# A change to a kernel

A Trainium2 kernel in raw Bass. Each change is traced through the code before it is run; then its result is given, and at the end why.

## The inputs

From the reference program:

~~~python
kernel_name = 'mk_conv_preact_d4_conv_nhwc256_r4_08f536'
~~~

The reference program's inputs, by name, type and shape:

~~~text
x: float32 [8, 16, 16, 64]
L0_conv_weight: float32 [144, 16, 16]
L0_conv_bias: float32 [16, 16]
L0_conv_gamma: float32 [16]
L0_conv_beta: float32 [16]
L0_conv_alpha: float32 [1]
L1_conv_Wq: float32 [64, 64]
L1_conv_Wk: float32 [64, 64]
L1_conv_Wv: float32 [64, 64]
L1_conv_w_lr: float32 [64]
L1_conv_w_forget: float32 [64]
L1_conv_w_eta: float32 [64]
L1_conv_w1_0: float32 [64, 128]
L1_conv_w2_0: float32 [128, 64]
L1_conv_w1_1: float32 [64, 128]
L1_conv_w2_1: float32 [128, 64]
L2_conv_W_qkv: float32 [192, 64]
L3_conv_in_w: float32 [64, 192]
L3_conv_in_b: float32 [192]
L3_conv_out_w: float32 [64, 64]
L3_conv_out_b: float32 [64]
L3_conv_gamma: float32 [64]
L3_conv_beta: float32 [64]
~~~

## The kernel

This version passes the check below. Parts that the changes do not touch are left out, as marked.

~~~python
from contextlib import ExitStack
import numpy as np
import concourse.bass as bass
from concourse import mybir
F32 = mybir.dt.float32
BF16 = mybir.dt.bfloat16
ALU = mybir.AluOpType
ACT = mybir.ActivationFunctionType
AX_X = mybir.AxisListType.X
B, H, W, C = 8, 16, 16, 64
BH, J = 2, 4
HW = H * W
POS = J * HW
NT = 2 * POS
P = 128
E1 = 128
NS = H
TOK = B * W
NK = 9
PADW = H + 6
NHD = 8
BANK = 512
GEPS = 1e-5
GC = 0.044715
GS = float(np.sqrt(2.0 / np.pi))
FILL = 1
GRAD_SCALE = 2.0 / (W * C)
MAX_LR = 0.1
CONST_COLS = {}
def _const_layout():
    at = 0
    for name, width in (("ident", P), ("pair_half", P), ("sum16", P), ("ones64", P), ("dup64", P), ("head_sel", BH * NHD),
                        ("center_d", C), ("block_j", J), ("half_sel", 2 * P), ("tok_sel", J * P), ("gate_scale", 2),
                        ("eps", 1)):
        CONST_COLS[name] = (at, at + width)
        at += width
    return at
NCONST = _const_layout()
PARAM_COLS = {}
def _param_layout():
    at = 0
    for name, width in (("conv_bias", 2), ("conv_gamma", 2), ("conv_beta", 2), ("conv_alpha", 1), ("wk", P), ("wv", P),
                        ("wq", P), ("gates", 6), ("mats_e", 3 * C), ("w1_0", E1), ("mats_d", 2 * E1), ("attn_q", P),
                        ("attn_k", P), ("attn_v", P), ("scan_w", 3 * P), ("scan_b", 3), ("out_w", P), ("out_b", 1),
                        ("ln_gamma", 1), ("ln_beta", 1)):
        PARAM_COLS[name] = (at, at + width)
        at += width
    return at
NPARAM = _param_layout()
def conv_attn_scan_kernel(nc, xs_d, band_d, const_d, param_d, out_d):
    ctx = ExitStack()
    with ctx:
        def sb(name, shape):
            return ctx.enter_context(nc.sbuf_tensor(name, shape, F32))
        sems = {}
        def sem(name):
            if name not in sems:
                sems[name] = ctx.enter_context(nc.semaphore(name))
            return sems[name]
        ps = ctx.enter_context(nc.psum_tensor("ps", [P, 8, BANK], F32))
        psf = ps[:, :, :].rearrange("p b n -> p (b n)")
        const = sb("const_sb", [P, NCONST])
        param = sb("param_sb", [P, NPARAM])
        def cst(name, rows=P):
            a, b = CONST_COLS[name]
            return const[0:rows, a:b]
        def par(name):
            a, b = PARAM_COLS[name]
            return param[:, a:b]
        ident = cst("ident")
        def carve(arena):
            at = [0]
            def take(*dims):
                n = int(np.prod(dims))
                flat = arena[:, at[0]:at[0] + n]
                at[0] += n
                if len(dims) == 1:
                    return flat
                names = "abc"[:len(dims)]
                return flat.rearrange(f"p ({' '.join(names)}) -> p {' '.join(names)}", **dict(zip(names, dims)))
            return take
# ... lines 82 to 109 left out
        vbd = sb("vbd", [P, NS * TOK])
        ktok = sb("ktok", [P, NS * P])
        gates = sb("gates", [6, POS])
# ... lines 113 to 118 left out
        keep_now = sb("keep_now", [P, 12])
        lrn = sb("lrn", [P, NS])
        lrh = sb("lrh", [P, NS])
        we = mem_cols(3, 8 * C)
        w10 = mem_cols(J * E1)
        wd = mem_cols(3, J * E1)
# ... lines 125 to 128 left out
        act_u = sb("act_u", [P, 2, P])
# ... lines 130 to 136 left out
        z_g = sb("z_g", [P, 2, P])
        h1bd = sb("h1bd", [P, P])
        h1mv = sb("h1mv", [P, P])
        rbd = sb("rbd", [P, P])
        dhbd = sb("dhbd", [P, P])
        dz = sb("dz", [P, 2, P])
        u_tok = sb("u_tok", [P, 2, P])
        dz_tok = sb("dz_tok", [P, 2, P])
        k_fbd = mem_cols(BANK)
        h1_fbd = mem_cols(BANK)
        r_fbd = mem_cols(BANK)
        dh_fbd = mem_cols(BANK)
# ... lines 149 to 165 left out
        SW, SH = B * W, H * W
# ... lines 167 to 184 left out
        def seq_w(buf, lo, hi):
            return buf[:, :].rearrange("p (b w s) -> p b s w", b=B, w=W)[:, lo:hi, 1:H + 1, :]
        def seq_h(buf, lo, hi):
            return buf[:, :].rearrange("p (h w s) -> p s h w", h=H, w=W)[:, 1 + lo:1 + hi, :, :]
        def bhw(ap, n=B):
            return ap.rearrange("p (b h w) -> p b h w", b=n, h=H)
        def halves(buf_cols, b2):
            return buf_cols.rearrange("p (j g w) -> p j g w", j=J, g=BH)[64 * b2:64 * b2 + 64, :, b2, :]
        block = ctx.enter_context(nc.Block())
        @block.sync
        def _(sp):
            sp.dma_start(xs[:, :, :], xs_d).then_inc(sem("x_in"), 16)
            sp.dma_start(const[:, :], const_d).then_inc(sem("const_in"), 16)
            sp.dma_start(band[:, :], band_d).then_inc(sem("band_in"), 16)
            sp.dma_start(param[:, :], param_d).then_inc(sem("param_in"), 16)
            for q in range(2):
                sp.wait_ge(sem("xo_ready"), q + 1)
                sp.dma_start(out_d[:, q, :, :], xo[:, q, :, :]).then_inc(sem("out_done"), 16)
            sp.wait_ge(sem("out_done"), 32)
        @block.gpsimd
        def _(pool):
            pool.memset(inv512[:, :], 1.0 / 512.0).then_inc(sem("inv512_set"), 1)
            pool.memset(xpad[:, :, :, :], 0.0).then_inc(sem("xpad_zero"), 1)
            pool.memset(zero[:, :], 0.0).then_inc(sem("zero_set"), 1)
            pool.memset(kbd[:, :], 0.0).then_inc(sem("bd_zero"), 1)
            pool.memset(vbd[:, :], 0.0).then_inc(sem("bd_zero"), 1)
            pool.memset(h1bd[:, :], 0.0).then_inc(sem("bd_zero"), 1)
            pool.memset(rbd[:, :], 0.0).then_inc(sem("bd_zero"), 1)
            pool.memset(dhbd[:, :], 0.0).then_inc(sem("bd_zero"), 1)
            pool.memset(kpad[:, :, :, :], 0.0).then_inc(sem("kv_zero"), 1)
            pool.memset(vpad[:, :, :, :], 0.0).then_inc(sem("kv_zero"), 1)
            pool.wait_ge(sem("const_in"), 16)
            pool.wait_ge(sem("coef_ready"), 1)
            pool.wait_ge(sem("ktok_ready"), 1)
            with pool.Fori(0, NS) as t:
                pool.wait_ge(sem("g10"), t + 1)
                pool.wait_ge(sem("ktok_ready"), 1)
                pool.tensor_tensor(k_fbd[:, :].rearrange("p (j n) -> p j n", j=J),
                                   ktok[:, bass.ts(t, P)].unsqueeze(1).broadcast_to([P, J, P]),
                                   cst("block_j").unsqueeze(2).broadcast_to([P, J, P]), ALU.mult).then_inc(sem("k_fbd"), 1)
                pool.wait_ge(sem("h1_ready"), t + 1)
                pool.wait_ge(sem("v_ready"), 2)
                pool.tensor_tensor(h1mv[:, :], h1bd[:, :], vbd[:, bass.ts(t, P)], ALU.subtract).then_inc(sem("h1mv"), 1)
                pool.tensor_copy(keep_now[:, 0:8], keep_e[:, bass.ts(t, 8)]).then_inc(sem("keep_now"), 1)
                pool.tensor_copy(keep_now[:, 8:12], keep_d[:, bass.ts(t, J)]).then_inc(sem("keep_now"), 1)
                pool.wait_ge(sem("keep_now"), 2 * t + 2)
                for m, s in ((2, "w21_new"), (1, "w11_new"), (0, "w20_new")):
                    pool.wait_ge(sem(s), t + 1)
                    pool.tensor_tensor(qe[:, m, :].rearrange("p (b d) -> p b d", b=8),
                                       we[:, m, :].rearrange("p (b d) -> p b d", b=8),
                                       keep_now[:, 0:8].unsqueeze(2).broadcast_to([P, 8, C]),
                                       ALU.mult).then_inc(sem("q_e"), 1)
                pool.wait_ge(sem("w10_new"), t + 1)
                pool.tensor_tensor(q10[:, :].rearrange("p (j e) -> p j e", j=J), w10[:, :].rearrange("p (j e) -> p j e", j=J),
                                   keep_now[:, 8:12].unsqueeze(2).broadcast_to([P, J, E1]),
                                   ALU.mult).then_inc(sem("q_10"), 1)
            pool.wait_ge(sem("hf_done"), 2)
            for buf, n in ((lam_w, H), (in_w, H), (lam_h, B), (in_h, B)):
                pool.memset(buf[:, :].rearrange("p (n s) -> p n s", s=n + 1)[:, :, 0], 0.0).then_inc(sem("scan_zero"), 1)
        @block.scalar
        def _(act):
# ... lines 246 to 248 left out
            act.wait_ge(sem("gvar0"), 1)
            act.activation(gst[:, 3, :], gst[:, 2, :], ACT.Sqrt, bias=cst("eps")).then_inc(sem("gstd0"), 1)
            act.wait_ge(sem("cvar"), 1)
            act.activation(csm[:, 2, :], csm[:, 1, :], ACT.Sqrt, bias=cst("eps")).then_inc(sem("cstd"), 1)
            act.wait_ge(sem("caff"), 1)
            for m in range(2):
# ... lines 255 to 257 left out
            act.wait_ge(sem("x1_tp"), 1)
            act.activation(xc[:, :], psf[:, 2 * BANK:4 * BANK], ACT.Copy).then_inc(sem("x1_ready"), 1)
            act.wait_ge(sem("nvar"), 1)
            act.activation(nsm[:, 2, :], nsm[:, 1, :], ACT.Sqrt, bias=cst("eps")).then_inc(sem("nstd"), 1)
            for n, raw in ((0, kraw), (1, qraw)):
                act.wait_ge(sem("kq_done"), n + 1)
# ... lines 264 to 270 left out
            for b2 in range(BH):
                act.activation(vbd[:, :].rearrange("p (t j g w) -> p g t j w", t=NS, j=J, g=BH)[64 * b2:64 * b2 + 64, b2],
                               psf[64 * b2:64 * b2 + 64, 6 * BANK:8 * BANK].rearrange("p (j t w) -> p t j w", j=J, t=NS),
                               ACT.Copy).then_inc(sem("v_ready"), 1)
            act.wait_ge(sem("gate_done"), 1)
            act.activation(gates[:, :], psf[0:6, 0:POS], ACT.Sigmoid).then_inc(sem("gate_sig"), 1)
            act.preload_act_table_set("gelu_apprx_tanh_and_others")
            with act.Fori(0, NS) as t:
                def hidden(i, done, ready, kept):
                    act.wait_ge(sem(done), t + 1)
                    act.activation(act_u[:, i, :], ps[:, 4, P * i:P * i + P], ACT.Gelu_apprx_tanh).then_inc(sem(ready), 1)
                    act.activation(z_sq[:, i, :], ps[:, 4, P * i:P * i + P], ACT.Square)
                    act.activation(z_cp[:, i, :], ps[:, 4, P * i:P * i + P], ACT.Copy).then_inc(sem(kept), 1)
                def tanhs(i, y, th, t2):
                    act.wait_ge(sem(y), t + 1)
                    act.activation(z_t[:, i, :], z_y[:, i, :], ACT.Tanh, scale=GS * GC).then_inc(sem(th), 1)
                    act.wait_ge(sem(th), t + 1)
                    act.activation(z_t2[:, i, :], z_t[:, i, :], ACT.Square).then_inc(sem(t2), 1)
                def turned(m, bank, tp, cp):
                    act.wait_ge(sem(tp), t + 1)
                    act.activation(wd[:, m, :], ps[:, bank, :], ACT.Copy).then_inc(sem(cp), 1)
                def token_rows(out, col, tp, done):
                    act.wait_ge(sem(tp), t + 1)
                    act.activation(out, ps[:, 6, col:col + P], ACT.Copy).then_inc(sem(done), 1)
                hidden(0, "z0_done", "u0_ready", "z0_kept")
                token_rows(u_tok[:, 0, :], 0, "u0_tp", "u0_tok")
                tanhs(0, "y0", "tanh0", "t2_0")
                hidden(1, "z1_done", "u1_ready", "z1_kept")
                turned(0, 6, "w20_tp", "w20_d")
                token_rows(u_tok[:, 1, :], P, "u1_tp", "u1_tok")
                tanhs(1, "y1", "tanh1", "t2_1")
                token_rows(dz_tok[:, 1, :], 2 * P, "dz1_tp", "dz1_tok")
                token_rows(dz_tok[:, 0, :], 3 * P, "dz0_tp", "dz0_tok")
                turned(2, 6, "w21_tp", "w21_d")
                turned(1, 7, "w11_tp", "w11_d")
            act.wait_ge(sem("wm_tp"), 1)
            act.activation(w10m[:, :], ps[:, 4, 0:E1], ACT.Copy, scale=1.0 / B)
            act.activation(w11m[:, :], ps[:, 4, E1:2 * E1], ACT.Copy).then_inc(sem("wm_ready"), 1)
            for i in range(2):
                for n in range(4):
                    act.wait_ge(sem("zf_done"), 4 * i + n + 1)
                    act.activation(uf[:, n * BANK:(n + 1) * BANK], ps[:, n, :], ACT.Gelu_apprx_tanh).then_inc(sem("uf_ready"), 1)
            act.wait_ge(sem("nvar"), 2)
            act.activation(nsm[:, 2, :], nsm[:, 1, :], ACT.Sqrt, bias=cst("eps")).then_inc(sem("nstd"), 1)
            act.wait_ge(sem("aqkv_done"), 1)
            act.activation(aq[:, :], psf[:, 0:2 * BANK], ACT.Copy).then_inc(sem("aq_ready"), 1)
            act.wait_ge(sem("kv_zero"), 2)
            act.wait_ge(sem("aqkv_done"), 3)
            act.activation(vpad[:, :, 3:3 + H, 3:3 + W], bhw(psf[:, 4 * BANK:6 * BANK], J), ACT.Copy).then_inc(sem("av_ready"), 1)
            act.wait_ge(sem("sub_ready"), 1)
            act.activation(att[:, :, :], att[:, :, :], ACT.Exp, scale=float((C // NHD) ** -0.5)).then_inc(sem("exp_done"), 1)
            act.wait_ge(sem("att_ready"), 1)
            for n in range(NK):
                if n >= 2:
                    act.wait_ge(sem("att_tp"), n - 1)
                act.activation(attx[n % 2][:, :].rearrange("p (h d) -> p h d", d=C // NHD),
                               att[:, n, :].unsqueeze(2).broadcast_to([P, P, C // NHD]), ACT.Copy).then_inc(sem("attx_ready"), 1)
            act.wait_ge(sem("nvar"), 3)
            act.activation(nsm[:, 2, :], nsm[:, 1, :], ACT.Sqrt, bias=cst("eps")).then_inc(sem("nstd"), 1)
            act.wait_ge(sem("scan_zero"), 4)
            act.wait_ge(sem("nbias_set"), 1)
# ... lines 332 to 357 left out
        def _(dve):
            linked = [0]
            def link(ins):
                linked[0] += 1
                ins.then_inc(sem("dve_link"), 1)
                dve.wait_ge(sem("dve_link"), linked[0])
# ... lines 364 to 370 left out
            def group_cols(row):
                return gst[:, row, :].rearrange("p (b g) -> p b g", b=B).unsqueeze(3).broadcast_to([P, B, C // 2, 2])
# ... lines 373 to 388 left out
            link(dve.tensor_tensor(csm[:, 3, :], csm[:, 0, :], csm[:, 0, :], ALU.mult))
            dve.tensor_tensor(csm[:, 1, :], csm[:, 1, :], csm[:, 3, :], ALU.subtract).then_inc(sem("cvar"), 1)
            dve.wait_ge(sem("cstd"), 1)
            link(dve.reciprocal(csm[:, 2, :], csm[:, 2, :]))
# ... lines 393 to 396 left out
            dve.tensor_scalar(alpha_n[:, :], par("conv_alpha"), -1.0, None, ALU.mult)
            dve.tensor_scalar(csm[:, 6:8, :], csm[:, 4:6, :], -1.0, None, ALU.mult).then_inc(sem("caff"), 1)
            for m in range(2):
                dve.wait_ge(sem("relu"), m + 1)
# ... lines 401 to 403 left out
            def group_norm(n):
                for j in range(J):
                    dve.bn_stats(nst[:, j, :], xc[:, j * HW:(j + 1) * HW]).then_inc(sem("bn_part"), 1)
                dve.wait_ge(sem("bn_part"), J * (n + 1))
                for j in range(J):
                    last = dve.bn_aggr(nmv[:, j, :], nst[:, j, :])
                link(last)
                link(dve.tensor_tensor(nsm[:, 4, :], nmv[:, :, 0], nmv[:, :, 0], ALU.mult))
                dve.tensor_copy(nsm[:, 6, :], nmv[:, :, 0])
                dve.tensor_tensor(nsm[:, 7, :], nsm[:, 4, :], nmv[:, :, 1], ALU.add).then_inc(sem("npart"), 1)
                dve.wait_ge(sem("ngroup"), n + 1)
                link(dve.tensor_copy(nsm[:, 0:2, :], ps[:, 7, 0:2 * J].rearrange("p (s j) -> p s j", s=2)))
                link(dve.tensor_tensor(nsm[:, 3, :], nsm[:, 0, :], nsm[:, 0, :], ALU.mult))
                dve.tensor_tensor(nsm[:, 1, :], nsm[:, 1, :], nsm[:, 3, :], ALU.subtract).then_inc(sem("nvar"), 1)
                dve.wait_ge(sem("nstd"), n + 1)
                link(dve.reciprocal(nsm[:, 5, :], nsm[:, 2, :]))
                for j in range(J):
                    dve.tensor_scalar(xn[:, j * HW:(j + 1) * HW], xc[:, j * HW:(j + 1) * HW], nsm[:, 0, j:j + 1],
                                      nsm[:, 5, j:j + 1], ALU.subtract, ALU.mult).then_inc(sem("xn_ready"), 1)
            dve.wait_ge(sem("x1_ready"), 1)
            group_norm(0)
            for m, new, turned in ((0, "w20_new", None), (1, "w11_new", "w11_d"), (2, "w21_new", "w21_d")):
                dve.tensor_copy(we[:, m, :].rearrange("p (b d) -> p b d", b=8),
                                par("mats_e")[:, m * C:(m + 1) * C].unsqueeze(1).broadcast_to([P, 8, C])).then_inc(sem(new), 1)
                if turned:
                    dve.tensor_copy(wd[:, m, :].rearrange("p (j e) -> p j e", j=J),
                                    par("mats_d")[:, (m - 1) * E1:m * E1].unsqueeze(1).broadcast_to([P, J, E1]))\
                       .then_inc(sem(turned), 1)
            dve.tensor_copy(w10[:, :].rearrange("p (j e) -> p j e", j=J), par("w1_0").unsqueeze(1).broadcast_to([P, J, E1]))\
               .then_inc(sem("w10_new"), 1)
            for n in range(2):
# ... lines 435 to 458 left out
            dve.tensor_copy(lrn[:, :], ps[:, 7, 384:384 + NS])
            dve.tensor_scalar(lrh[:, :], ps[:, 7, 384:384 + NS], 0.5, None, ALU.mult).then_inc(sem("coef_ready"), 1)
            dve.wait_ge(sem("coef_ready"), 1)
            dve.wait_ge(sem("ktok_tp"), 1)
            dve.tensor_tensor(ktok[:, :].rearrange("p (t n) -> p t n", t=NS),
                              psf[:, 2 * BANK:6 * BANK].rearrange("p (t n) -> p t n", t=NS),
                              lrh[:, :].unsqueeze(2).broadcast_to([P, NS, P]), ALU.mult).then_inc(sem("ktok_ready"), 1)
            dve.wait_ge(sem("m_zero"), 3)
            dve.wait_ge(sem("g10"), 1)
            dve.wait_ge(sem("v_ready"), 2)
            with dve.Fori(0, NS) as t:
                def mom_scale(m, done):
                    if m < 3:
                        v = ps[:, m, :].rearrange("p (b d) -> p b d", b=8)
                        dve.tensor_tensor(v, v, eta_e[:, bass.ts(t, 8)].unsqueeze(2).broadcast_to([P, 8, C]), ALU.mult)\
                           .then_inc(sem(done), 1)
                    else:
                        v = ps[:, 3, :].rearrange("p (j e) -> p j e", j=J)
                        dve.tensor_tensor(v, v, eta_d[:, bass.ts(t, J)].unsqueeze(2).broadcast_to([P, J, E1]), ALU.mult)\
                           .then_inc(sem(done), 1)
                def arg(i, kept, y):
                    dve.wait_ge(sem(kept), t + 1)
                    dve.scalar_tensor_tensor(z_y[:, i, :], z_sq[:, i, :], 1.0 / GC, z_cp[:, i, :], ALU.add, ALU.mult)\
                       .then_inc(sem(y), 1)
                def slope(i, t2, s1, s2, g):
                    dve.wait_ge(sem(t2), t + 1)
                    dve.scalar_tensor_tensor(z_s1[:, i, :], z_t2[:, i, :], -1.0, z_cp[:, i, :], ALU.add, ALU.mult).then_inc(sem(s1), 1)
                    dve.wait_ge(sem(s1), t + 1)
                    dve.scalar_tensor_tensor(z_s2[:, i, :], z_sq[:, i, :], 1.0 / (3.0 * GC), z_s1[:, i, :], ALU.add, ALU.mult)\
                       .then_inc(sem(s2), 1)
                    dve.wait_ge(sem(s2), t + 1)
                    dve.scalar_tensor_tensor(z_g[:, i, :], z_s2[:, i, :], -3.0 * GC * GS, z_t[:, i, :], ALU.mult, ALU.add)\
                       .then_inc(sem(g), 1)
                def by_pair(out, col, tp, done, scale):
                    dve.wait_ge(sem(tp), t + 1)
                    dve.scalar_tensor_tensor(out[:, :].rearrange("p (j n) -> p j n", j=J),
                                             ps[:, 7, col:col + P].unsqueeze(1).broadcast_to([P, J, P]), scale,
                                             cst("block_j").unsqueeze(2).broadcast_to([P, J, P]), ALU.mult, ALU.mult)\
                       .then_inc(sem(done), 1)
                def updated(m, grad, q, q_at, done):
                    dve.wait_ge(sem(grad), t + (1 if m < 3 else 2))
                    dve.wait_ge(sem(q), q_at)
                    if m < 3:
                        dve.tensor_tensor(we[:, m, :], ps[:, m, :], qe[:, m, :], ALU.add).then_inc(sem(done), 1)
                    else:
                        dve.tensor_tensor(w10[:, :], ps[:, 3, :], q10[:, :], ALU.add).then_inc(sem(done), 1)
                mom_scale(2, "m21_scaled")
                mom_scale(1, "m11_scaled")
                dve.wait_ge(sem("h1_ps"), t + 1)
                for b2 in range(BH):
                    last = dve.tensor_tensor(halves(h1bd[:, :], b2), halves(ps[:, 5, 0:P], b2),
                                             halves(kbd[:, bass.ts(t, P)], b2), ALU.add)
                last.then_inc(sem("h1_ready"), 1)
                arg(0, "z0_kept", "y0")
                mom_scale(0, "m20_scaled")
                by_pair(h1_fbd, 0, "h1_tp", "h1_fbd", lrh[:, bass.ds(t, 1)])
                arg(1, "z1_kept", "y1")
                mom_scale(3, "m10_scaled")
                dve.wait_ge(sem("h1mv"), t + 1)
                dve.wait_ge(sem("h2_ps"), t + 1)
                for b2 in range(BH):
                    last = dve.tensor_tensor(halves(rbd[:, :], b2), halves(ps[:, 5, P:2 * P], b2), halves(h1mv[:, :], b2), ALU.add)
                last.then_inc(sem("r_ready"), 1)
                slope(1, "t2_1", "s1_1", "s2_1", "g_1")
                dve.wait_ge(sem("g_1"), t + 1)
                dve.wait_ge(sem("du1_done"), t + 1)
                dve.scalar_tensor_tensor(dz[:, 1, :], z_g[:, 1, :], 1.0, ps[:, 4, 2 * P:3 * P], ALU.add, ALU.mult).then_inc(sem("dz1_ready"), 1)
                by_pair(r_fbd, P, "r_tp", "r_fbd", lrn[:, bass.ds(t, 1)])
                dve.wait_ge(sem("r_ready"), t + 1)
                dve.wait_ge(sem("dh1_ps"), t + 1)
                for b2 in range(BH):
                    last = dve.scalar_tensor_tensor(halves(dhbd[:, :], b2), halves(ps[:, 5, 2 * P:3 * P], b2), 0.5,
                                                    halves(rbd[:, :], b2), ALU.mult, ALU.add)
                last.then_inc(sem("dh1_ready"), 1)
                slope(0, "t2_0", "s1_0", "s2_0", "g_0")
                dve.wait_ge(sem("g_0"), t + 1)
                dve.wait_ge(sem("du0_done"), t + 1)
                dve.scalar_tensor_tensor(dz[:, 0, :], z_g[:, 0, :], 1.0, ps[:, 4, 3 * P:4 * P], ALU.add, ALU.mult).then_inc(sem("dz0_ready"), 1)
                by_pair(dh_fbd, 2 * P, "dh1_tp", "dh_fbd", lrn[:, bass.ds(t, 1)])
                updated(2, "g21", "q_e", 3 * t + 1, "w21_new")
                updated(1, "g11", "q_e", 3 * t + 2, "w11_new")
                updated(3, "g10", "q_10", t + 1, "w10_new")
                updated(0, "g20", "q_e", 3 * t + 3, "w20_new")
            dve.wait_ge(sem("w10_new"), NS + 1)
            dve.wait_ge(sem("w20_new"), NS + 1)
            dve.tensor_reduce(wms[:, :, :], we[:, :, :].rearrange("p m (b d) -> p m d b", b=8), AX_X, ALU.add)
            link(dve.tensor_reduce(w10s[:, :], w10[:, :].rearrange("p (j e) -> p e j", j=J), AX_X, ALU.add))
            dve.tensor_scalar(w11s[:, :, :], wms[:, 1, :].unsqueeze(1).broadcast_to([P, 2, C]), 1.0 / B, None, ALU.mult)
            dve.tensor_scalar(wme[:, :, :], wms[:, :, :], 1.0 / B, None, ALU.mult).then_inc(sem("wm_sum"), 1)
            dve.wait_ge(sem("hf_done"), 1)
            link(dve.tensor_tensor(hf[:, :], psf[:, 4 * BANK:6 * BANK], qt[:, :], ALU.add))
# ... lines 550 to 559 left out
            def shifted(buf, n):
                dy, dx = 3 * (n // 3), 3 * (n % 3)
                return buf[:, :, dy:dy + H, dx:dx + W]
# ... lines 563 to 569 left out
            dve.tensor_tensor(att[:, :, :], s_all.rearrange("p (k n) -> p k n", k=NK),
                              mx[:, :].unsqueeze(1).broadcast_to([P, NK, P]), ALU.subtract).then_inc(sem("sub_ready"), 1)
            dve.wait_ge(sem("exp_done"), 1)
            link(dve.tensor_reduce(rs[:, :], att[:, :, :].rearrange("p k n -> p n k"), AX_X, ALU.add))
# ... lines 574 to 615 left out
        def _(pe):
# ... lines 617 to 643 left out
            def norm_group(n):
                pe.wait_ge(sem("npart"), n + 1)
                pe.matmul(ps[:, 7, 0:2 * J], cst("pair_half"), nsm[:, 6:8, :].rearrange("p s j -> p (s j)"), start=True, stop=True)\
                  .then_inc(sem("ngroup"), 1)
# ... lines 648 to 650 left out
            def project(bank, w, src):
                for n in range(2):
                    mm = pe.matmul(ps[:, bank + n, :], w, src[:, n * BANK:(n + 1) * BANK], start=True, stop=True)
                return mm
            project(0, par("wk"), xn).then_inc(sem("kq_done"), 1)
            project(2, par("wq"), xn).then_inc(sem("kq_done"), 1)
# ... lines 657 to 673 left out
            pe.wait_ge(sem("vals"), 1)
            pe.wait_ge(sem("v_ready"), 2)
            for i, gate in ((0, 2), (1, 1)):
                for b2 in range(BH):
# ... lines 678 to 692 left out
            with pe.Fori(0, NS) as t:
                def per_pair(bank, col, w, x):
                    for j in range(J):
                        mm = pe.matmul(ps[:, bank, col + 32 * j:col + 32 * j + 32], w[:, P * j:P * j + P],
                                       x[:, 32 * j:32 * j + 32], start=True, stop=True)
                    return mm
                def turn(bank, col, x):
                    return pe.transpose(ps[:, bank, col:col + P], x, ident)
                def turn_weights(bank, m):
                    for j in range(J):
                        mm = turn(bank, P * j, we[:, m, P * j:P * j + P])
                    return mm
                def keep_warm(bank):
                    for _ in range(FILL):
                        pe.matmul(ps[:, bank, :], zero_bf[:, 0:P], zero_bf[:, :], start=True, stop=True)
                keep_warm(4)
                pe.wait_ge(sem("w10_new"), t + 1)
                for j in range(J):
                    mm = pe.matmul(ps[:, 4, 32 * j:32 * j + 32], w10[:, P * j:P * j + P], kbd[:, bass.ds(t * P + 32 * j, 32)],
                                   start=True, stop=True)
                mm.then_inc(sem("z0_done"), 1)
                keep_warm(5)
                pe.wait_ge(sem("w20_new"), t + 1)
                pe.wait_ge(sem("u0_ready"), t + 1)
                per_pair(5, 0, we[:, 0, :], act_u[:, 0, :]).then_inc(sem("h1_ps"), 1)
                pe.wait_ge(sem("w21_d"), t + 1)
                turn(6, 0, act_u[:, 0, :]).then_inc(sem("u0_tp"), 1)
                pe.wait_ge(sem("z0_kept"), t + 1)
                keep_warm(4)
                pe.wait_ge(sem("w11_d"), t + 1)
                pe.wait_ge(sem("h1_ready"), t + 1)
                per_pair(4, P, wd[:, 1, :], h1bd).then_inc(sem("z1_done"), 1)
                turn(7, 0, h1bd[:, :]).then_inc(sem("h1_tp"), 1)
                pe.wait_ge(sem("u0_tok"), t + 1)
                turn_weights(6, 0).then_inc(sem("w20_tp"), 1)
                keep_warm(5)
                pe.wait_ge(sem("u1_ready"), t + 1)
                per_pair(5, P, we[:, 2, :], act_u[:, 1, :]).then_inc(sem("h2_ps"), 1)
                pe.wait_ge(sem("w20_d"), t + 1)
                turn(6, P, act_u[:, 1, :]).then_inc(sem("u1_tp"), 1)
                pe.wait_ge(sem("z1_kept"), t + 1)
                keep_warm(4)
                pe.wait_ge(sem("r_ready"), t + 1)
                per_pair(4, 2 * P, wd[:, 2, :], rbd).then_inc(sem("du1_done"), 1)
                pe.wait_ge(sem("h1_fbd"), t + 1)
                turn(7, P, rbd[:, :]).then_inc(sem("r_tp"), 1)
                keep_warm(5)
                pe.wait_ge(sem("dz1_ready"), t + 1)
                per_pair(5, 2 * P, we[:, 1, :], dz[:, 1, :]).then_inc(sem("dh1_ps"), 1)
                pe.wait_ge(sem("u1_tok"), t + 1)
                turn(6, 2 * P, dz[:, 1, :]).then_inc(sem("dz1_tp"), 1)
                pe.wait_ge(sem("m21_scaled"), t + 1)
                pe.wait_ge(sem("r_fbd"), t + 1)
                pe.matmul(ps[:, 2, :], u_tok[:, 1, :], r_fbd[:, :], start=False, stop=False, skip_group_check=True).then_inc(sem("g21"), 1)
                pe.wait_ge(sem("dh1_ready"), t + 1)
                per_pair(4, 3 * P, wd[:, 0, :], dhbd).then_inc(sem("du0_done"), 1)
                turn(7, 2 * P, dhbd[:, :]).then_inc(sem("dh1_tp"), 1)
                pe.wait_ge(sem("dz1_tok"), t + 1)
                pe.wait_ge(sem("m11_scaled"), t + 1)
                pe.matmul(ps[:, 1, :], dz_tok[:, 1, :], h1_fbd[:, :], start=False, stop=False, skip_group_check=True).then_inc(sem("g11"), 1)
                pe.wait_ge(sem("dz0_ready"), t + 1)
                turn(6, 3 * P, dz[:, 0, :]).then_inc(sem("dz0_tp"), 1)
                pe.wait_ge(sem("m10_scaled"), t + 1)
                pe.wait_ge(sem("k_fbd"), t + 1)
                pe.wait_ge(sem("dz0_tok"), t + 1)
                for j in range(J):
                    mm = pe.matmul(ps[:, 3, P * j:P * j + P], k_fbd[:, P * j:P * j + P], dz_tok[:, 0, :], start=False, stop=False,
                                   skip_group_check=True)
                mm.then_inc(sem("g10"), 1)
                pe.wait_ge(sem("m20_scaled"), t + 1)
                pe.wait_ge(sem("dh_fbd"), t + 1)
                pe.matmul(ps[:, 0, :], u_tok[:, 0, :], dh_fbd[:, :], start=False, stop=False, skip_group_check=True).then_inc(sem("g20"), 1)
                pe.wait_ge(sem("w21_new"), t + 2)
                turn_weights(6, 2).then_inc(sem("w21_tp"), 1)
                pe.wait_ge(sem("w11_new"), t + 2)
                turn_weights(7, 1).then_inc(sem("w11_tp"), 1)
            pe.wait_ge(sem("wm_sum"), 1)
            pe.matmul(ps[:, 4, 0:E1], cst("dup64"), w10s[:, :], start=True, stop=True)
            pe.transpose(ps[:, 4, E1:2 * E1], w11s[:, :, :].rearrange("p g d -> p (g d)"), ident).then_inc(sem("wm_tp"), 1)
            pe.wait_ge(sem("wm_ready"), 1)
            def up(w, src, i):
                for n in range(4):
                    bh, half = n // 2, n % 2
                    if i:
                        pe.wait_ge(sem("uf_ready"), 4 * i)
                    pe.matmul(ps[:, n, :], w[64 * bh:64 * bh + 64, :], src[64 * bh:64 * bh + 64, half * BANK:(half + 1) * BANK],
                              start=True, stop=True).then_inc(sem("zf_done"), 1)
            def down(w, bank, i):
                for n in range(4):
                    bh, half = n // 2, n % 2
                    pe.wait_ge(sem("uf_ready"), 4 * i + n + 1)
                    mm = pe.matmul(ps[64 * bh:64 * bh + 64, bank + half, :], w, uf[:, n * BANK:(n + 1) * BANK], start=True, stop=True)
                mm.then_inc(sem("hf_done"), 1)
# ... lines 786 to 791 left out
            pe.wait_ge(sem("xn_ready"), 2 * J)
            project(0, par("attn_q"), xn).then_inc(sem("aqkv_done"), 1)
            project(2, par("attn_k"), xn).then_inc(sem("aqkv_done"), 1)
            project(4, par("attn_v"), xn).then_inc(sem("aqkv_done"), 1)
            pe.wait_ge(sem("aq_ready"), 1)
            pe.wait_ge(sem("ak_ready"), 1)
# ... lines 798 to 803 left out
            def turn_att(n):
                if n >= 2:
                    pe.wait_ge(sem("pv_ready"), n - 1)
                a0 = (2 if n % 2 else 0) * BANK
                pe.wait_ge(sem("attx_ready"), n + 1)
                for i in range(8):
                    mm = pe.transpose(psf[:, a0 + i * P:a0 + (i + 1) * P], attx[n % 2][:, i * P:(i + 1) * P], ident)
                mm.then_inc(sem("att_tp"), 1)
# ... lines 812 to 851 left out
    def put(name, value):
        a, b = CONST_COLS[name]
        v = np.asarray(value, np.float32).reshape(-1, b - a)
        c[:v.shape[0], a:b] = v
# ... lines 856 to 865 left out
    half = np.zeros((6, 2, BH, 64), np.float32)
# ... lines 867 to 878 left out
def _block_diag(m):
    out = np.zeros((2 * m.shape[0], 2 * m.shape[1]), np.float32)
    out[:m.shape[0], :m.shape[1]] = m
    out[m.shape[0]:, m.shape[1]:] = m
    return out
def kernel(x, L0_conv_weight, L0_conv_bias, L0_conv_gamma, L0_conv_beta, L0_conv_alpha, L1_conv_Wq, L1_conv_Wk, L1_conv_Wv,
# ... lines 885 to 896 left out
    def put(name, value):
        a, b = PARAM_COLS[name]
        blk[:, a:b] = np.asarray(value).reshape(P, b - a)
    def rows16(v):
        return np.repeat(np.asarray(v).reshape(2, 8), 16, axis=1).T
    def twice(m):
        return np.concatenate([np.asarray(m)] * 2, axis=0)
    put("conv_bias", np.asarray(L0_conv_bias).reshape(2, P).T)
# ... lines 905 to 910 left out
    put("gates", _block_diag(np.stack([np.asarray(L1_conv_w_lr), np.asarray(L1_conv_w_forget), np.asarray(L1_conv_w_eta)], axis=1)))
    put("mats_e", np.concatenate([np.asarray(L1_conv_w2_0), np.asarray(L1_conv_w1_1).T, np.asarray(L1_conv_w2_1)], axis=1))
    put("w1_0", twice(L1_conv_w1_0))
    put("mats_d", twice(np.concatenate([np.asarray(L1_conv_w1_1), np.asarray(L1_conv_w2_1).T], axis=1)))
    wqkv = np.asarray(L2_conv_W_qkv).reshape(3, C, C)
    for n, name in enumerate(("attn_q", "attn_k", "attn_v")):
        put(name, _block_diag(wqkv[n].T))
# ... lines 918 to 928 left out
    args = [nc.dram_tensor(n, a.shape, F32, kind="ExternalInput").ap() for n, a in arrays.items()]
    out = nc.dram_tensor("out", (P, 2, J, P), F32, kind="ExternalOutput").ap()
# ... lines 931 to 935 left out
~~~

## The check

Each version is built for the chip and then run in the instruction-level simulator with its race detector on. The run must end, and the outputs must be finite and agree with the reference within bounds. A version can fail by a data race, a semaphore race, a deadlock, NaN or inf, wrong values, a read of memory that it has not written, or a refusal by the build. The simulator fills memory that was never written with NaN and refuses most reads of bytes that still belong to an earlier tile.

## Change 1, to the kernel above

~~~diff
--- before.py
+++ after.py
@@ -23,7 +23,7 @@
 GEPS = 1e-5
 GC = 0.044715
 GS = float(np.sqrt(2.0 / np.pi))
-FILL = 1
+FILL = (2, 0, 0, 2)
 GRAD_SCALE = 2.0 / (W * C)
 MAX_LR = 0.1
 CONST_COLS = {}
@@ -40,7 +40,7 @@
 def _param_layout():
     at = 0
     for name, width in (("conv_bias", 2), ("conv_gamma", 2), ("conv_beta", 2), ("conv_alpha", 1), ("wk", P), ("wv", P),
-                        ("wq", P), ("gates", 6), ("mats_e", 3 * C), ("w1_0", E1), ("mats_d", 2 * E1), ("attn_q", P),
+                        ("wq", P), ("gates", 6), ("mats_e", 3 * C), ("w1_0", E1), ("attn_q", P),
                         ("attn_k", P), ("attn_v", P), ("scan_w", 3 * P), ("scan_b", 3), ("out_w", P), ("out_b", 1),
                         ("ln_gamma", 1), ("ln_beta", 1)):
         PARAM_COLS[name] = (at, at + width)
@@ -137,6 +137,8 @@
         z_g = sb("z_g", [P, 2, P])
         h1bd = sb("h1bd", [P, P])
         h1mv = sb("h1mv", [P, P])
+        h1_tok = sb("h1_tok", [P, P])
+        spread_h1 = sb("spread_h1", [P, J])
         rbd = sb("rbd", [P, P])
         dhbd = sb("dhbd", [P, P])
         dz = sb("dz", [P, 2, P])
@@ -222,18 +224,27 @@
                 pool.tensor_tensor(k_fbd[:, :].rearrange("p (j n) -> p j n", j=J),
                                    ktok[:, bass.ts(t, P)].unsqueeze(1).broadcast_to([P, J, P]),
                                    cst("block_j").unsqueeze(2).broadcast_to([P, J, P]), ALU.mult).then_inc(sem("k_fbd"), 1)
-                pool.wait_ge(sem("h1_ready"), t + 1)
-                pool.wait_ge(sem("v_ready"), 2)
-                pool.tensor_tensor(h1mv[:, :], h1bd[:, :], vbd[:, bass.ts(t, P)], ALU.subtract).then_inc(sem("h1mv"), 1)
                 pool.tensor_copy(keep_now[:, 0:8], keep_e[:, bass.ts(t, 8)]).then_inc(sem("keep_now"), 1)
                 pool.tensor_copy(keep_now[:, 8:12], keep_d[:, bass.ts(t, J)]).then_inc(sem("keep_now"), 1)
-                pool.wait_ge(sem("keep_now"), 2 * t + 2)
-                for m, s in ((2, "w21_new"), (1, "w11_new"), (0, "w20_new")):
-                    pool.wait_ge(sem(s), t + 1)
+                pool.tensor_tensor(spread_h1[:, :], cst("block_j"), lrh[:, bass.ds(t, 1)].broadcast_to([P, J]),
+                                   ALU.mult).then_inc(sem("keep_now"), 1)
+                pool.wait_ge(sem("keep_now"), 3 * t + 3)
+                def kept_part(m, new):
+                    pool.wait_ge(sem(new), t + 1)
                     pool.tensor_tensor(qe[:, m, :].rearrange("p (b d) -> p b d", b=8),
                                        we[:, m, :].rearrange("p (b d) -> p b d", b=8),
                                        keep_now[:, 0:8].unsqueeze(2).broadcast_to([P, 8, C]),
                                        ALU.mult).then_inc(sem("q_e"), 1)
+                kept_part(2, "w21_new")
+                pool.wait_ge(sem("h1_ready"), t + 1)
+                pool.wait_ge(sem("v_ready"), 2)
+                pool.tensor_tensor(h1mv[:, :], h1bd[:, :], vbd[:, bass.ts(t, P)], ALU.subtract).then_inc(sem("h1mv"), 1)
+                kept_part(1, "w11_new")
+                kept_part(0, "w20_new")
+                pool.wait_ge(sem("h1_tok"), t + 1)
+                pool.tensor_tensor(h1_fbd[:, :].rearrange("p (j n) -> p j n", j=J),
+                                   h1_tok[:, :].unsqueeze(1).broadcast_to([P, J, P]),
+                                   spread_h1[:, :].unsqueeze(2).broadcast_to([P, J, P]), ALU.mult).then_inc(sem("h1_fbd"), 1)
                 pool.wait_ge(sem("w10_new"), t + 1)
                 pool.tensor_tensor(q10[:, :].rearrange("p (j e) -> p j e", j=J), w10[:, :].rearrange("p (j e) -> p j e", j=J),
                                    keep_now[:, 8:12].unsqueeze(2).broadcast_to([P, J, E1]),
@@ -289,20 +300,21 @@
                 def turned(m, bank, tp, cp):
                     act.wait_ge(sem(tp), t + 1)
                     act.activation(wd[:, m, :], ps[:, bank, :], ACT.Copy).then_inc(sem(cp), 1)
-                def token_rows(out, col, tp, done):
+                def token_rows(out, bank, col, tp, done):
                     act.wait_ge(sem(tp), t + 1)
-                    act.activation(out, ps[:, 6, col:col + P], ACT.Copy).then_inc(sem(done), 1)
+                    act.activation(out, ps[:, bank, col:col + P], ACT.Copy).then_inc(sem(done), 1)
                 hidden(0, "z0_done", "u0_ready", "z0_kept")
-                token_rows(u_tok[:, 0, :], 0, "u0_tp", "u0_tok")
+                turned(1, 7, "w11_tp", "w11_d")
+                token_rows(u_tok[:, 0, :], 6, 0, "u0_tp", "u0_tok")
                 tanhs(0, "y0", "tanh0", "t2_0")
                 hidden(1, "z1_done", "u1_ready", "z1_kept")
                 turned(0, 6, "w20_tp", "w20_d")
-                token_rows(u_tok[:, 1, :], P, "u1_tp", "u1_tok")
+                token_rows(h1_tok[:, :], 7, 0, "h1_tp", "h1_tok")
                 tanhs(1, "y1", "tanh1", "t2_1")
-                token_rows(dz_tok[:, 1, :], 2 * P, "dz1_tp", "dz1_tok")
-                token_rows(dz_tok[:, 0, :], 3 * P, "dz0_tp", "dz0_tok")
+                token_rows(u_tok[:, 1, :], 7, P, "u1_tp", "u1_tok")
                 turned(2, 6, "w21_tp", "w21_d")
-                turned(1, 7, "w11_tp", "w11_d")
+                token_rows(dz_tok[:, 1, :], 6, 2 * P, "dz1_tp", "dz1_tok")
+                token_rows(dz_tok[:, 0, :], 6, 3 * P, "dz0_tp", "dz0_tok")
             act.wait_ge(sem("wm_tp"), 1)
             act.activation(w10m[:, :], ps[:, 4, 0:E1], ACT.Copy, scale=1.0 / B)
             act.activation(w11m[:, :], ps[:, 4, E1:2 * E1], ACT.Copy).then_inc(sem("wm_ready"), 1)
@@ -422,13 +434,9 @@
                                       nsm[:, 5, j:j + 1], ALU.subtract, ALU.mult).then_inc(sem("xn_ready"), 1)
             dve.wait_ge(sem("x1_ready"), 1)
             group_norm(0)
-            for m, new, turned in ((0, "w20_new", None), (1, "w11_new", "w11_d"), (2, "w21_new", "w21_d")):
+            for m, new in ((0, "w20_new"), (1, "w11_new"), (2, "w21_new")):
                 dve.tensor_copy(we[:, m, :].rearrange("p (b d) -> p b d", b=8),
                                 par("mats_e")[:, m * C:(m + 1) * C].unsqueeze(1).broadcast_to([P, 8, C])).then_inc(sem(new), 1)
-                if turned:
-                    dve.tensor_copy(wd[:, m, :].rearrange("p (j e) -> p j e", j=J),
-                                    par("mats_d")[:, (m - 1) * E1:m * E1].unsqueeze(1).broadcast_to([P, J, E1]))\
-                       .then_inc(sem(turned), 1)
             dve.tensor_copy(w10[:, :].rearrange("p (j e) -> p j e", j=J), par("w1_0").unsqueeze(1).broadcast_to([P, J, E1]))\
                .then_inc(sem("w10_new"), 1)
             for n in range(2):
@@ -480,12 +488,14 @@
                     dve.wait_ge(sem(kept), t + 1)
                     dve.scalar_tensor_tensor(z_y[:, i, :], z_sq[:, i, :], 1.0 / GC, z_cp[:, i, :], ALU.add, ALU.mult)\
                        .then_inc(sem(y), 1)
-                def slope(i, t2, s1, s2, g):
+                def slope_1(i, t2, s1):
                     dve.wait_ge(sem(t2), t + 1)
                     dve.scalar_tensor_tensor(z_s1[:, i, :], z_t2[:, i, :], -1.0, z_cp[:, i, :], ALU.add, ALU.mult).then_inc(sem(s1), 1)
+                def slope_2(i, s1, s2):
                     dve.wait_ge(sem(s1), t + 1)
                     dve.scalar_tensor_tensor(z_s2[:, i, :], z_sq[:, i, :], 1.0 / (3.0 * GC), z_s1[:, i, :], ALU.add, ALU.mult)\
                        .then_inc(sem(s2), 1)
+                def slope_3(i, s2, g):
                     dve.wait_ge(sem(s2), t + 1)
                     dve.scalar_tensor_tensor(z_g[:, i, :], z_s2[:, i, :], -3.0 * GC * GS, z_t[:, i, :], ALU.mult, ALU.add)\
                        .then_inc(sem(g), 1)
@@ -511,34 +521,37 @@
                 last.then_inc(sem("h1_ready"), 1)
                 arg(0, "z0_kept", "y0")
                 mom_scale(0, "m20_scaled")
-                by_pair(h1_fbd, 0, "h1_tp", "h1_fbd", lrh[:, bass.ds(t, 1)])
+                mom_scale(3, "m10_scaled")
+                slope_1(0, "t2_0", "s1_0")
                 arg(1, "z1_kept", "y1")
-                mom_scale(3, "m10_scaled")
+                slope_2(0, "s1_0", "s2_0")
+                slope_3(0, "s2_0", "g_0")
                 dve.wait_ge(sem("h1mv"), t + 1)
                 dve.wait_ge(sem("h2_ps"), t + 1)
                 for b2 in range(BH):
                     last = dve.tensor_tensor(halves(rbd[:, :], b2), halves(ps[:, 5, P:2 * P], b2), halves(h1mv[:, :], b2), ALU.add)
                 last.then_inc(sem("r_ready"), 1)
-                slope(1, "t2_1", "s1_1", "s2_1", "g_1")
+                slope_1(1, "t2_1", "s1_1")
+                slope_2(1, "s1_1", "s2_1")
+                slope_3(1, "s2_1", "g_1")
                 dve.wait_ge(sem("g_1"), t + 1)
                 dve.wait_ge(sem("du1_done"), t + 1)
                 dve.scalar_tensor_tensor(dz[:, 1, :], z_g[:, 1, :], 1.0, ps[:, 4, 2 * P:3 * P], ALU.add, ALU.mult).then_inc(sem("dz1_ready"), 1)
-                by_pair(r_fbd, P, "r_tp", "r_fbd", lrn[:, bass.ds(t, 1)])
+                by_pair(r_fbd, 2 * P, "r_tp", "r_fbd", lrn[:, bass.ds(t, 1)])
                 dve.wait_ge(sem("r_ready"), t + 1)
                 dve.wait_ge(sem("dh1_ps"), t + 1)
                 for b2 in range(BH):
                     last = dve.scalar_tensor_tensor(halves(dhbd[:, :], b2), halves(ps[:, 5, 2 * P:3 * P], b2), 0.5,
                                                     halves(rbd[:, :], b2), ALU.mult, ALU.add)
                 last.then_inc(sem("dh1_ready"), 1)
-                slope(0, "t2_0", "s1_0", "s2_0", "g_0")
                 dve.wait_ge(sem("g_0"), t + 1)
                 dve.wait_ge(sem("du0_done"), t + 1)
                 dve.scalar_tensor_tensor(dz[:, 0, :], z_g[:, 0, :], 1.0, ps[:, 4, 3 * P:4 * P], ALU.add, ALU.mult).then_inc(sem("dz0_ready"), 1)
-                by_pair(dh_fbd, 2 * P, "dh1_tp", "dh_fbd", lrn[:, bass.ds(t, 1)])
+                by_pair(dh_fbd, 3 * P, "dh1_tp", "dh_fbd", lrn[:, bass.ds(t, 1)])
                 updated(2, "g21", "q_e", 3 * t + 1, "w21_new")
-                updated(1, "g11", "q_e", 3 * t + 2, "w11_new")
                 updated(3, "g10", "q_10", t + 1, "w10_new")
                 updated(0, "g20", "q_e", 3 * t + 3, "w20_new")
+                updated(1, "g11", "q_e", 3 * t + 2, "w11_new")
             dve.wait_ge(sem("w10_new"), NS + 1)
             dve.wait_ge(sem("w20_new"), NS + 1)
             dve.tensor_reduce(wms[:, :, :], we[:, :, :].rearrange("p m (b d) -> p m d b", b=8), AX_X, ALU.add)
@@ -702,56 +715,62 @@
                     for j in range(J):
                         mm = turn(bank, P * j, we[:, m, P * j:P * j + P])
                     return mm
-                def keep_warm(bank):
-                    for _ in range(FILL):
+                def keep_warm(bank, n):
+                    for _ in range(n):
                         pe.matmul(ps[:, bank, :], zero_bf[:, 0:P], zero_bf[:, :], start=True, stop=True)
-                keep_warm(4)
+                def gradient(m, left, right, half):
+                    cols = slice(half * BANK // 2, (half + 1) * BANK // 2)
+                    return pe.matmul(ps[:, m, cols], left, right[:, cols], start=False, stop=False, skip_group_check=True)
                 pe.wait_ge(sem("w10_new"), t + 1)
                 for j in range(J):
                     mm = pe.matmul(ps[:, 4, 32 * j:32 * j + 32], w10[:, P * j:P * j + P], kbd[:, bass.ds(t * P + 32 * j, 32)],
                                    start=True, stop=True)
                 mm.then_inc(sem("z0_done"), 1)
-                keep_warm(5)
+                pe.wait_ge(sem("w11_new"), t + 1)
+                turn_weights(7, 1).then_inc(sem("w11_tp"), 1)
                 pe.wait_ge(sem("w20_new"), t + 1)
                 pe.wait_ge(sem("u0_ready"), t + 1)
                 per_pair(5, 0, we[:, 0, :], act_u[:, 0, :]).then_inc(sem("h1_ps"), 1)
-                pe.wait_ge(sem("w21_d"), t + 1)
                 turn(6, 0, act_u[:, 0, :]).then_inc(sem("u0_tp"), 1)
                 pe.wait_ge(sem("z0_kept"), t + 1)
-                keep_warm(4)
+                keep_warm(4, FILL[0])
                 pe.wait_ge(sem("w11_d"), t + 1)
                 pe.wait_ge(sem("h1_ready"), t + 1)
                 per_pair(4, P, wd[:, 1, :], h1bd).then_inc(sem("z1_done"), 1)
                 turn(7, 0, h1bd[:, :]).then_inc(sem("h1_tp"), 1)
                 pe.wait_ge(sem("u0_tok"), t + 1)
                 turn_weights(6, 0).then_inc(sem("w20_tp"), 1)
-                keep_warm(5)
+                keep_warm(5, FILL[1])
                 pe.wait_ge(sem("u1_ready"), t + 1)
                 per_pair(5, P, we[:, 2, :], act_u[:, 1, :]).then_inc(sem("h2_ps"), 1)
+                pe.wait_ge(sem("h1_tok"), t + 1)
+                turn(7, P, act_u[:, 1, :]).then_inc(sem("u1_tp"), 1)
                 pe.wait_ge(sem("w20_d"), t + 1)
-                turn(6, P, act_u[:, 1, :]).then_inc(sem("u1_tp"), 1)
+                turn_weights(6, 2).then_inc(sem("w21_tp"), 1)
                 pe.wait_ge(sem("z1_kept"), t + 1)
-                keep_warm(4)
+                keep_warm(4, FILL[2])
+                pe.wait_ge(sem("w21_d"), t + 1)
                 pe.wait_ge(sem("r_ready"), t + 1)
                 per_pair(4, 2 * P, wd[:, 2, :], rbd).then_inc(sem("du1_done"), 1)
-                pe.wait_ge(sem("h1_fbd"), t + 1)
-                turn(7, P, rbd[:, :]).then_inc(sem("r_tp"), 1)
-                keep_warm(5)
+                pe.wait_ge(sem("u1_tok"), t + 1)
+                turn(7, 2 * P, rbd[:, :]).then_inc(sem("r_tp"), 1)
+                keep_warm(5, FILL[3])
                 pe.wait_ge(sem("dz1_ready"), t + 1)
                 per_pair(5, 2 * P, we[:, 1, :], dz[:, 1, :]).then_inc(sem("dh1_ps"), 1)
-                pe.wait_ge(sem("u1_tok"), t + 1)
                 turn(6, 2 * P, dz[:, 1, :]).then_inc(sem("dz1_tp"), 1)
                 pe.wait_ge(sem("m21_scaled"), t + 1)
                 pe.wait_ge(sem("r_fbd"), t + 1)
-                pe.matmul(ps[:, 2, :], u_tok[:, 1, :], r_fbd[:, :], start=False, stop=False, skip_group_check=True).then_inc(sem("g21"), 1)
+                gradient(2, u_tok[:, 1, :], r_fbd, 0)
                 pe.wait_ge(sem("dh1_ready"), t + 1)
                 per_pair(4, 3 * P, wd[:, 0, :], dhbd).then_inc(sem("du0_done"), 1)
-                turn(7, 2 * P, dhbd[:, :]).then_inc(sem("dh1_tp"), 1)
+                turn(7, 3 * P, dhbd[:, :]).then_inc(sem("dh1_tp"), 1)
+                gradient(2, u_tok[:, 1, :], r_fbd, 1).then_inc(sem("g21"), 1)
                 pe.wait_ge(sem("dz1_tok"), t + 1)
-                pe.wait_ge(sem("m11_scaled"), t + 1)
-                pe.matmul(ps[:, 1, :], dz_tok[:, 1, :], h1_fbd[:, :], start=False, stop=False, skip_group_check=True).then_inc(sem("g11"), 1)
                 pe.wait_ge(sem("dz0_ready"), t + 1)
                 turn(6, 3 * P, dz[:, 0, :]).then_inc(sem("dz0_tp"), 1)
+                pe.wait_ge(sem("m11_scaled"), t + 1)
+                pe.wait_ge(sem("h1_fbd"), t + 1)
+                gradient(1, dz_tok[:, 1, :], h1_fbd, 0)
                 pe.wait_ge(sem("m10_scaled"), t + 1)
                 pe.wait_ge(sem("k_fbd"), t + 1)
                 pe.wait_ge(sem("dz0_tok"), t + 1)
@@ -761,11 +780,9 @@
                 mm.then_inc(sem("g10"), 1)
                 pe.wait_ge(sem("m20_scaled"), t + 1)
                 pe.wait_ge(sem("dh_fbd"), t + 1)
-                pe.matmul(ps[:, 0, :], u_tok[:, 0, :], dh_fbd[:, :], start=False, stop=False, skip_group_check=True).then_inc(sem("g20"), 1)
-                pe.wait_ge(sem("w21_new"), t + 2)
-                turn_weights(6, 2).then_inc(sem("w21_tp"), 1)
-                pe.wait_ge(sem("w11_new"), t + 2)
-                turn_weights(7, 1).then_inc(sem("w11_tp"), 1)
+                gradient(0, u_tok[:, 0, :], dh_fbd, 0)
+                gradient(0, u_tok[:, 0, :], dh_fbd, 1).then_inc(sem("g20"), 1)
+                gradient(1, dz_tok[:, 1, :], h1_fbd, 1).then_inc(sem("g11"), 1)
             pe.wait_ge(sem("wm_sum"), 1)
             pe.matmul(ps[:, 4, 0:E1], cst("dup64"), w10s[:, :], start=True, stop=True)
             pe.transpose(ps[:, 4, E1:2 * E1], w11s[:, :, :].rearrange("p g d -> p (g d)"), ident).then_inc(sem("wm_tp"), 1)
@@ -911,7 +928,6 @@
     put("gates", _block_diag(np.stack([np.asarray(L1_conv_w_lr), np.asarray(L1_conv_w_forget), np.asarray(L1_conv_w_eta)], axis=1)))
     put("mats_e", np.concatenate([np.asarray(L1_conv_w2_0), np.asarray(L1_conv_w1_1).T, np.asarray(L1_conv_w2_1)], axis=1))
     put("w1_0", twice(L1_conv_w1_0))
-    put("mats_d", twice(np.concatenate([np.asarray(L1_conv_w1_1), np.asarray(L1_conv_w2_1).T], axis=1)))
     wqkv = np.asarray(L2_conv_W_qkv).reshape(3, C, C)
     for n, name in enumerate(("attn_q", "attn_k", "attn_v")):
         put(name, _block_diag(wqkv[n].T))
~~~

### Trace

1. The diff, in order.
- `FILL` becomes `(2, 0, 0, 2)`. `mats_d` leaves the parameter layout and the host `put`.
- New SBUF: `h1_tok` [P,128] and `spread_h1` [P,4].
- Pool: adds `spread_h1`, moves `h1mv` after `kept_part(2)`, and takes over `h1_fbd`; `keep_now` counts 3 per trip.
- ACT: `w11_tp` is copied early from bank 7; `h1_tok` and `u1_tok` come from bank 7; `w21` is turned mid trip.
- DVE setup: the initial `wd` copies and the first `w11_d`/`w21_d` increments go.
- DVE loop: slopes are split and reordered, `by_pair` columns become 2P and 3P, and the updates run 2, 3, 0, 1.
- PE: weight turns move into the trip, gradients of banks 2, 1 and 0 are split in halves, and the trailing turns go.

2. Do the parameter columns still agree? `PARAM_COLS` is rebuilt from the layout, and both `mats_d` readers and its `put` are removed. Uses are by name. The `wd` seed is replaced by PE turning `we[:, 1]` and `we[:, 2]`, whose contents `mats_e` supplies: w1_1 transposed and w2_1. Turned, these give w1_1 and w2_1 transposed, which are the two `mats_d` values. The initial data is equivalent.

3. Counts. `w11_d` is now raised only by ACT, so it stands at t+1 after trip t; PE waits t+1 after issuing `w11_tp`. At t=0 it is 1, at t=7 it is 8, at t=15 it is 16. `w21_d` is the same. `w11_tp` needs `w11_new >= t+1`: 1 from setup, then one per update. `keep_now` reaches 3, 24 and 48 at t=0, 7 and 15, matching `3 * t + 3`. `q_e` order stays 2, 1, 0, so the thresholds 3t+1, 3t+3 and 3t+2 fit their matrices.

4. Bank 7. PE writes the w11 turn, and `w11_d` precedes `turn(7, 0)`. `h1_tok` precedes `turn(7, P)`, `u1_tok` precedes `turn(7, 2P)`, and `r_fbd` precedes `turn(7, 3P)`. The next trip's w11 turn follows `w11_new`, which DVE raises after `dh_fbd`. Before t=0 DVE reads columns 384 on for `lrn`/`lrh`. Is that ordered before the new early turn? PE's setup lines are partly left out. The old loop began with a write to bank 4, which DVE reads for `ktok` after the `coef_ready` wait, so a clean old version needs an order past that point. No failure is shown here.

5. Bank 6. At trip t `u0_tp` follows the PE wait on `dz0_tok` of trip t-1. The w20 turn follows `u0_tok`, the w21 turn follows `w20_d`, the dz1 turn follows `w21_d`, and the dz0 turn follows `dz1_tok`. Each copy by ACT finishes before the next PE write.

6. Banks 4 and 5. Fill matmuls of bank 4 follow `z0_kept`. Fill matmuls of bank 5 follow `r_ready`, by when DVE has read columns P:2P. `du1` follows `z1_kept`, `du0` follows `dh1_ready`, and `dh1` follows `dz1_ready`. No reader overlaps.

7. Split gradients. Both halves use `start=False`, so no bits are cleared, and together they cover 512 columns. `g21`, `g20` and `g11` ride on the last half. DVE touches bank 1 only in `mom_scale(1)`, before `m11_scaled`, and in `updated(1)`, after `g11`. Arithmetic and bank order hold.

8. Deadlock. ACT's `tanhs(0)` needs `y0`, which DVE gives after `h1_ready`; PE gives `h1_ps` without any tanh. DVE's `slope_1(0)` needs only `t2_0`, before `z1_kept`. Pool reaches `h1mv` on `w21_new` and `h1_ready`. Pool's `h1_fbd` needs `h1_tok`, which ACT gives after `w20_tp`. PE's wait on `w21_d` needs ACT past `y1` and `u1_tok`, both available before `r_ready`. DVE's final waits g21, g10, g20, g11 match PE's issue order. No cycle.

9. Pool operands. `spread_h1` multiplies two SBUF operands with a 4-wide broadcast, legal for Pool, and `lrh` is ready by `coef_ready`. Its result is waited for through `keep_now`. Rewriting it next trip follows `g10`, which followed `h1_fbd`. `keep_now` is rewritten after its earlier Pool reads, one core handling the same partitions in sequence. The passing DVE code had a similar same-engine write after read, `updated(2)` then the next trip's `mom_scale(2)`, so this is a small doubt.

10. PE reads `we[:, 2]` without a `w21_new` wait. At t=0 `w10_new` is raised after all three `we` seeds; later `w20_new` follows update 2. Ordered.

11. The update order against the code after the loop. Before, the order was 2, 1, 3, 0, and DVE then ran `dve.wait_ge(sem("w10_new"), NS + 1)` and `dve.wait_ge(sem("w20_new"), NS + 1)`. The last update was m=0, so its completion covered the others. Now the last is `updated(1, "g11", "q_e", 3 * t + 2, "w11_new")`. At t=15 it writes `we[:, 1, :]` and raises `w11_new` to 17. The next DVE data instruction is `dve.tensor_reduce(wms[:, :, :], we[:, :, :]...)`, which reads `we[:, 1, :]`.

12. Does any wait cover that write? `w10_new` and `w20_new` reach 17 from the two updates issued before it, so both waits can pass while the m=1 write is in flight. PE's `w11_new` waits are at t+1, at most 16, and no other engine feeds DVE a later signal. The exit from `Fori` is a sequencer branch, not a printed completion wait. The Trainium skill's VectorE page states that DRAIN does not make a same-engine read after write safe. The kernel itself uses `link(...)` for such pairs. This pair is adjacent with no completion wait, on every schedule.

13. Weighing: the buffers, banks, counts and cycles of the loop close. The reduce of `we[:, 1, :]` is unordered with its producer, since the final waits still name m=0 as last. That is a data race between two accesses to SBUF. Wrong values would be secondary, because the race detector meets the pair first. The forecast is a data race, with some doubt over what loop exit orders.

Verdict before the run: it fails with a data race (chance of passing: 8 in 100).

### Result

The version failed with a data race.

~~~text
RaceCondition: Single-core race (core 0)
WRITE(keep_now) without proper synchronization with prior op READ(keep_now) which is Pool instruction #25, but this WRITE is only synchronized with Pool instructions through #24.
Prior Instruction I-128 :  PL TensorTensor wait:S[w10_new]>=R[Pool_tmp_81] out=[dt.float32@arena_mem_set+5120:[[7680, 128], [1, 512]]] in=[dt.float32@arena_mem_set+1536:[[7680, 128], [1, 512]], dt.float32@keep_now_set+8:[[12, 128], [1, 4], [0, 128]]] op=AluOpType.mult  update:S[q_10]++1
Current Instruction I-99 :  PL TensorCopy out=[dt.float32@keep_now_set+8:[[12, 128], [1, 4]]] in=[dt.float32@keep_d_set:R[Pool_tmp_104][[64, 128], [1, 4]]]  update:S[keep_now]++1
~~~

## Trying a fix

Prior I-128 is Pool's `q10` multiply, instruction #25, reading `keep_now[:, 8:12]` (the `+8`). Current I-99 is the next trip's copy into those columns, ordered only through #24. In trip t its cover is `g10` at t+1: PE's previous trip waited for `h1_fbd`, the Pool operation just before `q10`, but never for `q_10`. The change moved the copies above the `h1_ready` wait, which had implied the previous `w10_new`, hence `q_10`. Step 9 excused this. A repair can order that copy after the old multiply. `w10_new` at t+1 does: DVE raises it after `q_10` at t, and it needs nothing from Pool's new trip. The same lost cover follows the DVE loop: the last update now writes `we[:, 1]`, so `w11_new` at `NS + 1` must precede the reduce.

~~~diff
--- before.py
+++ after.py
@@ -225,4 +225,5 @@
                                    ktok[:, bass.ts(t, P)].unsqueeze(1).broadcast_to([P, J, P]),
                                    cst("block_j").unsqueeze(2).broadcast_to([P, J, P]), ALU.mult).then_inc(sem("k_fbd"), 1)
+                pool.wait_ge(sem("w10_new"), t + 1)
                 pool.tensor_copy(keep_now[:, 0:8], keep_e[:, bass.ts(t, 8)]).then_inc(sem("keep_now"), 1)
                 pool.tensor_copy(keep_now[:, 8:12], keep_d[:, bass.ts(t, J)]).then_inc(sem("keep_now"), 1)
@@ -555,4 +556,5 @@
             dve.wait_ge(sem("w10_new"), NS + 1)
             dve.wait_ge(sem("w20_new"), NS + 1)
+            dve.wait_ge(sem("w11_new"), NS + 1)
             dve.tensor_reduce(wms[:, :, :], we[:, :, :].rearrange("p m (b d) -> p m d b", b=8), AX_X, ALU.add)
             link(dve.tensor_reduce(w10s[:, :], w10[:, :].rearrange("p (j e) -> p e j", j=J), AX_X, ALU.add))
~~~

The early wait covers both `keep_now` copies; at t=0 the setup supplies count 1. The next `w10_new` increment needs this trip's `q_10`, so it follows the wait. `w11_new` reaches 17: one setup increment and 16 updates, so the final wait can end. No cycle or memory is added. The remaining risk is a hidden race around bank 7 in left-out setup, or DVE's bank 1 update followed closely by its next scaling. Chance of passing: 78 in 100.

The patched version passed the check.

The pass confirms that the early `w10_new` wait satisfies the race detector; the patched version was not run on a chip. The wait makes the missing order and asks for more than the pair needs, which is only the completion of the previous `q10` multiply: Pool's copies, `spread_h1` and `kept_part(2, ...)` can no longer overlap DVE's previous `updated(3, ...)`. The later `w10_new` wait in the trip is now redundant. Moving the multiply ahead of `h1_fbd` is another place to mend. The `w11_new` hunk was not tested alone. The forecast's remark on bank 7 setup rests on left-out lines.

## Why change 1 failed

The deciding rule, that this Pool write needs a wait or an explicit drain covering the earlier Pool read of the same bytes, comes from the message. Before the change, `h1_ready` stood before the copies and supplied that order. The Trainium skill's GPSIMD page says each core starts an instruction after finishing its share of the one before. Both operands start at the same partition, so each core reads before it overwrites: for this pair only the checker objects (chip not run).

The trace in hindsight. The forecast was right. Its cause was not the reported one: steps 11 and 12 decided it on the `we[:, 1, :]` reduce. That is a real second gap, which the patched version closes by waiting on `w11_new` for `NS + 1`; no run shows it failing alone.

Step 9 met the reported pair and closed it as "a small doubt", arguing from DVE. Step 13, "the buffers, banks, counts and cycles of the loop close", is false for `keep_now`, and "the race detector meets the pair first" is false of the `we[:, 1, :]` pair: it stopped on `keep_now`.

Step 4 rested on left-out PE lines; the patched version settles that doubt for the simulator.

To carry over. When a wait moves later in a loop, list every write it used to stand before, and check which signal now covers the previous trip's last reader of that buffer. When the last update of a loop changes, check that the waits after the loop name it.
